# Shared-expert stage: a five-bank PSUM ring for gate/up products with stage-wide progress counters, and a later slot for the low-row split

A Trainium2 kernel in raw Bass, reviewed for correctness before it was run.

## The reference

~~~python
import numpy as np
import jax
import jax.numpy as jnp
def _softmax(x, axis=-1):
    return jax.nn.softmax(x, axis=axis)
def _gelu(x):
    return jax.nn.gelu(x, approximate=True)
def _silu(x):
    return jax.nn.silu(x)
def _sigmoid(x):
    return jax.nn.sigmoid(x)
def _layernorm(x, axis=-1, eps=1e-05):
    m = jnp.mean(x, axis=axis, keepdims=True)
    v = jnp.var(x, axis=axis, keepdims=True)
    return (x - m) / jnp.sqrt(v + eps)
def _scatter_add(tgt, idx, src, axis=0):
    return tgt.at[idx].add(src)
def _segment_sum(src, seg, n):
    return jax.ops.segment_sum(src, seg, n)
kernel_name = 'mk_seq_preln_d2_jaxref_r4_5d5b9b'
def setup_inputs(seed: int=0):
    np.random.seed(seed)
    _w = jnp.asarray
    def _L0_attn_setup():
        import jax, jax.numpy as jnp
        import numpy as np
        EMB = 256
        HEADS = 16
        WINDOW = 128
        key = jax.random.key(seed)
        ks = jax.random.split(key, 9)
        B, N = (2, 512)
        s = 0.02
        f32 = jnp.float32
        return {'x': jax.random.normal(ks[0], (B, N, EMB), dtype=f32), 'Wq': jax.random.normal(ks[1], (EMB, EMB), dtype=f32) * s, 'bq': jnp.zeros((EMB,), dtype=f32), 'Wk': jax.random.normal(ks[2], (EMB, EMB), dtype=f32) * s, 'bk': jnp.zeros((EMB,), dtype=f32), 'Wv': jax.random.normal(ks[3], (EMB, EMB), dtype=f32) * s, 'bv': jnp.zeros((EMB,), dtype=f32), 'Wp': jax.random.normal(ks[4], (EMB, EMB), dtype=f32) * s, 'bp': jnp.zeros((EMB,), dtype=f32)}
    _L0_attn_in = _L0_attn_setup()
    def _L0_ffn_setup():
        import jax, jax.numpy as jnp
        import numpy as np
        B, T, D = (4, 1024, 256)
        E = 8
        TOP_K = 2
        FFN = 768
        HALF = FFN // 2
        def _kaiming_uniform(key, shape, fan_in):
            bound = 1.0 / np.sqrt(fan_in)
            return jax.random.uniform(key, shape, jnp.float32, -bound, bound)
        key = jax.random.key(seed)
        ks = jax.random.split(key, 7)
        x = jax.random.normal(ks[0], (B, T, D), jnp.float32)
        gate_w = _kaiming_uniform(ks[1], (E, D), D) * 0.01
        w_up = _kaiming_uniform(ks[2], (E, FFN, D), D)
        w_down = _kaiming_uniform(ks[3], (E, D, HALF), HALF)
        sg_gate = _kaiming_uniform(ks[4], (HALF, D), D)
        sg_up = _kaiming_uniform(ks[5], (HALF, D), D)
        sg_down = _kaiming_uniform(ks[6], (D, HALF), HALF)
        return {'x': x, 'gate_w': gate_w, 'w_up': w_up, 'w_down': w_down, 'sg_gate': sg_gate, 'sg_up': sg_up, 'sg_down': sg_down}
    _L0_ffn_in = _L0_ffn_setup()
    def _L1_attn_setup():
        import jax, jax.numpy as jnp
        import numpy as np
        B, S, H, HS, BLK = (4, 1024, 16, 256, 64)
        D = HS // H
        key = jax.random.key(seed)
        ks = jax.random.split(key, 7)
        s = np.float32(1.0 / np.sqrt(HS))
        return {'hidden_states': jax.random.normal(ks[0], (B, S, HS), jnp.float32), 'Wq': jax.random.normal(ks[1], (HS, HS), jnp.float32) * s, 'bq': jax.random.normal(ks[2], (HS,), jnp.float32) * s, 'Wk': jax.random.normal(ks[3], (HS, HS), jnp.float32) * s, 'bk': jax.random.normal(ks[4], (HS,), jnp.float32) * s, 'Wv': jax.random.normal(ks[5], (HS, HS), jnp.float32) * s, 'bv': jax.random.normal(ks[6], (HS,), jnp.float32) * s}
    _L1_attn_in = _L1_attn_setup()
    def _L1_ffn_setup():
        import jax, jax.numpy as jnp
        import numpy as np
        THRESH_FACTOR = 0.7
        def ternary_quantize(w):
            delta = THRESH_FACTOR * jnp.mean(jnp.abs(w))
            return jnp.where(w > delta, 1.0, jnp.where(w < -delta, -1.0, 0.0)).astype(w.dtype)
        key = jax.random.key(seed)
        k1, k2, k3 = jax.random.split(key, 3)
        B, S, D_IN, D_OUT = (8, 1024, 256, 256)
        inp = {'input': jax.random.normal(k1, (B, S, D_IN), dtype=jnp.float32), 'weight': jax.random.normal(k2, (D_OUT, D_IN), dtype=jnp.float32) * (1.0 / np.sqrt(D_IN)), 'alpha': jnp.ones((1,), dtype=jnp.float32), 'bias': jax.random.normal(k3, (D_OUT,), dtype=jnp.float32) * (1.0 / np.sqrt(D_IN))}
        return inp
    _L1_ffn_in = _L1_ffn_setup()
    _d = {'L0_attn_x': _L0_attn_in['x'], 'L0_attn_Wq': _L0_attn_in['Wq'], 'L0_attn_bq': _L0_attn_in['bq'], 'L0_attn_Wk': _L0_attn_in['Wk'], 'L0_attn_bk': _L0_attn_in['bk'], 'L0_attn_Wv': _L0_attn_in['Wv'], 'L0_attn_bv': _L0_attn_in['bv'], 'L0_attn_Wp': _L0_attn_in['Wp'], 'L0_attn_bp': _L0_attn_in['bp'], 'L0_ffn_gate_w': _L0_ffn_in['gate_w'], 'L0_ffn_w_up': _L0_ffn_in['w_up'], 'L0_ffn_w_down': _L0_ffn_in['w_down'], 'L0_ffn_sg_gate': _L0_ffn_in['sg_gate'], 'L0_ffn_sg_up': _L0_ffn_in['sg_up'], 'L0_ffn_sg_down': _L0_ffn_in['sg_down'], 'L1_attn_Wq': _L1_attn_in['Wq'], 'L1_attn_bq': _L1_attn_in['bq'], 'L1_attn_Wk': _L1_attn_in['Wk'], 'L1_attn_bk': _L1_attn_in['bk'], 'L1_attn_Wv': _L1_attn_in['Wv'], 'L1_attn_bv': _L1_attn_in['bv'], 'L1_ffn_weight': _L1_ffn_in['weight'], 'L1_ffn_alpha': _L1_ffn_in['alpha'], 'L1_ffn_bias': _L1_ffn_in['bias']}
    _x0 = _d['L0_attn_x']
    _d['L0_attn_x'] = jax.random.normal(jax.random.fold_in(jax.random.key(seed), 1), (8, 1024, 256), dtype=_x0.dtype)
    del _x0
    return _d
def reference(L0_attn_x, L0_attn_Wq, L0_attn_bq, L0_attn_Wk, L0_attn_bk, L0_attn_Wv, L0_attn_bv, L0_attn_Wp, L0_attn_bp, L0_ffn_gate_w, L0_ffn_w_up, L0_ffn_w_down, L0_ffn_sg_gate, L0_ffn_sg_up, L0_ffn_sg_down, L1_attn_Wq, L1_attn_bq, L1_attn_Wk, L1_attn_bk, L1_attn_Wv, L1_attn_bv, L1_ffn_weight, L1_ffn_alpha, L1_ffn_bias):
    def _L0_attn_ref(x, Wq, bq, Wk, bk, Wv, bv, Wp, bp):
        import jax, jax.numpy as jnp
        import numpy as np
        EMB = 256
        HEADS = 16
        WINDOW = 128
        B, N, E = x.shape
        H = HEADS
        d = E // H
        def proj(W, b):
            y = jnp.einsum('bne,fe->bnf', x, W) + b
            return y.reshape(B, N, H, d).transpose(0, 2, 1, 3)
        q = proj(Wq, bq)
        k = proj(Wk, bk)
        v = proj(Wv, bv)
        energy = jnp.einsum('bhqd,bhkd->bhqk', q, k)
        idx = jnp.arange(N)
        out_of_window = jnp.abs(idx[:, None] - idx[None, :]) > WINDOW
        fmin = jnp.finfo(jnp.float32).min
        energy = jnp.where(out_of_window, fmin, energy)
        scaling = jnp.sqrt(jnp.float32(E))
        att = jax.nn.softmax(energy / scaling, axis=-1)
        out = jnp.einsum('bhqk,bhkd->bhqd', att, v)
        out = out.transpose(0, 2, 1, 3).reshape(B, N, E)
        return jnp.einsum('bne,fe->bnf', out, Wp) + bp
    def _L0_ffn_ref(x, gate_w, w_up, w_down, sg_gate, sg_up, sg_down):
        import jax, jax.numpy as jnp
        import numpy as np
        B, T, D = (4, 1024, 256)
        E = 8
        TOP_K = 2
        FFN = 768
        HALF = FFN // 2
        def _kaiming_uniform(key, shape, fan_in):
            bound = 1.0 / np.sqrt(fan_in)
            return jax.random.uniform(key, shape, jnp.float32, -bound, bound)
        b, t, d = x.shape
        xf = x.reshape(b * t, d)
        N = xf.shape[0]
        logits = xf @ gate_w.T
        topk_logits, topk_idx = jax.lax.top_k(logits, TOP_K)
        topk_w = jax.nn.softmax(topk_logits.astype(jnp.float32), axis=-1).astype(x.dtype)
        comb = jnp.zeros((N, E), x.dtype).at[jnp.arange(N)[:, None], topk_idx].add(topk_w)
        wg = w_up[:, :HALF, :]
        wu = w_up[:, HALF:, :]
        out = jnp.zeros_like(xf)
        for e in range(E):
            g = xf @ wg[e].T
            u = xf @ wu[e].T
            y = jax.nn.silu(g) * u @ w_down[e].T
            out = out + comb[:, e:e + 1] * y
        shared = jax.nn.silu(xf @ sg_gate.T) * (xf @ sg_up.T) @ sg_down.T
        return (shared + out).reshape(b, t, d)
    def _L1_attn_ref(hidden_states, Wq, bq, Wk, bk, Wv, bv):
        import jax, jax.numpy as jnp
        import numpy as np
        B, S, H, HS, BLK = (4, 1024, 16, 256, 64)
        D = HS // H
        b, m, _ = hidden_states.shape
        h, d, wm = (H, D, BLK)
        wn = wm
        nb = m // wm
        scale = np.float32(1.0 / np.sqrt(d))
        def heads(x):
            return x.reshape(b, m, h, d).transpose(0, 2, 1, 3)
        q = heads(hidden_states @ Wq.T + bq)
        k = heads(hidden_states @ Wk.T + bk)
        v = heads(hidden_states @ Wv.T + bv)
        qb = q.reshape(b, h, nb, wm, d)
        kb = k.reshape(b, h, nb, wn, d)
        vb = v.reshape(b, h, nb, wn, d)
        def attend(qx, kx, vx):
            scores = jnp.einsum('bhqd,bhkd->bhqk', qx, kx) * scale
            return jnp.einsum('bhqk,bhkd->bhqd', jax.nn.softmax(scores, axis=-1), vx)
        first_ctx = attend(qb[:, :, 0], k, v)[:, :, None]
        k2 = jnp.concatenate([kb[:, :, 0], kb[:, :, 1], kb[:, :, 2], kb[:, :, -1]], axis=2)
        v2 = jnp.concatenate([vb[:, :, 0], vb[:, :, 1], vb[:, :, 2], vb[:, :, -1]], axis=2)
        second_ctx = attend(qb[:, :, 1], k2, v2)[:, :, None]
        exp_k = jnp.concatenate([kb[:, :, 1:-3], kb[:, :, 2:-2], kb[:, :, 3:-1]], axis=3)
        exp_v = jnp.concatenate([vb[:, :, 1:-3], vb[:, :, 2:-2], vb[:, :, 3:-1]], axis=3)
        mq = qb[:, :, 2:-2]
        inner = jnp.einsum('bhlqd,bhlkd->bhlqk', mq, exp_k) * scale
        first_band = jnp.einsum('bhlqd,bhkd->bhlqk', mq, kb[:, :, 0]) * scale
        last_band = jnp.einsum('bhlqd,bhkd->bhlqk', mq, kb[:, :, -1]) * scale
        band = jnp.concatenate([first_band, inner, last_band], axis=-1)
        aw = jax.nn.softmax(band, axis=-1)
        mid_ctx = jnp.einsum('bhlqk,bhlkd->bhlqd', aw[..., wn:4 * wn], exp_v)
        mid_ctx = mid_ctx + jnp.einsum('bhlqk,bhkd->bhlqd', aw[..., :wn], vb[:, :, 0])
        mid_ctx = mid_ctx + jnp.einsum('bhlqk,bhkd->bhlqd', aw[..., -wn:], vb[:, :, -1])
        k3 = jnp.concatenate([kb[:, :, 0], kb[:, :, -3], kb[:, :, -2], kb[:, :, -1]], axis=2)
        v3 = jnp.concatenate([vb[:, :, 0], vb[:, :, -3], vb[:, :, -2], vb[:, :, -1]], axis=2)
        second_last_ctx = attend(qb[:, :, -2], k3, v3)[:, :, None]
        last_ctx = attend(qb[:, :, -1], k, v)[:, :, None]
        ctx = jnp.concatenate([first_ctx, second_ctx, mid_ctx, second_last_ctx, last_ctx], axis=2)
        return ctx.reshape(b, h, m, d).transpose(0, 2, 1, 3).reshape(b, m, h * d)
    def _L1_ffn_ref(input, weight, alpha, bias):
        import jax, jax.numpy as jnp
        import numpy as np
        THRESH_FACTOR = 0.7
        def ternary_quantize(w):
            delta = THRESH_FACTOR * jnp.mean(jnp.abs(w))
            return jnp.where(w > delta, 1.0, jnp.where(w < -delta, -1.0, 0.0)).astype(w.dtype)
        w_ternary = ternary_quantize(weight)
        w_eff = w_ternary * alpha
        out = jnp.einsum('bsd,od->bso', input, w_eff) + bias
        return out
    x = L0_attn_x
    x = x + _L0_attn_ref(_layernorm(x, axis=-1), L0_attn_Wq, L0_attn_bq, L0_attn_Wk, L0_attn_bk, L0_attn_Wv, L0_attn_bv, L0_attn_Wp, L0_attn_bp)
    x = x + _L0_ffn_ref(_layernorm(x, axis=-1), L0_ffn_gate_w, L0_ffn_w_up, L0_ffn_w_down, L0_ffn_sg_gate, L0_ffn_sg_up, L0_ffn_sg_down)
    x = x + _L1_attn_ref(_layernorm(x, axis=-1), L1_attn_Wq, L1_attn_bq, L1_attn_Wk, L1_attn_bk, L1_attn_Wv, L1_attn_bv)
    x = x + _L1_ffn_ref(_layernorm(x, axis=-1), L1_ffn_weight, L1_ffn_alpha, L1_ffn_bias)
    return x
_drawn_inputs = setup_inputs
def setup_inputs(seed=0):
    import zlib
    import numpy as np
    out = dict(_drawn_inputs(seed))
    spreads = {'L0_attn_bq': (0.0, 0.8),
     'L0_attn_bk': (0.0, 0.8),
     'L0_attn_bv': (0.0, 0.1),
     'L0_attn_bp': (0.0, 0.1)}
    factors = {'L0_attn_Wq': 8.0,
     'L0_attn_Wk': 8.0,
     'L0_attn_Wv': 5.86,
     'L1_attn_bq': 8.0,
     'L1_attn_bk': 8.0,
     'L1_ffn_bias': 8.0}
    for name, (base, spread) in spreads.items():
        noise = np.random.default_rng([zlib.crc32(name.encode()), seed]).standard_normal(out[name].shape)
        drawn = base * np.exp(spread * noise) if base else spread * noise
        out[name] = jnp.asarray(drawn.astype(out[name].dtype))
    for name, factor in factors.items():
        out[name] = (out[name] * factor).astype(out[name].dtype)
    return out
~~~

## The kernel before

This version passed the check below.

Parts that the change does not touch are left out, as marked.

~~~python
from contextlib import ExitStack
import numpy as np
import concourse.bass as bass
from concourse import mybir
ALU = mybir.AluOpType
ACT = mybir.ActivationFunctionType
AXX = mybir.AxisListType.X
F32 = mybir.dt.float32
F16 = mybir.dt.float16
BF16 = mybir.dt.bfloat16
U32 = mybir.dt.uint32
P = 128
B, N, D = 8, 1024, 256
T = B * N
NT = T // P
TB = N // P
CH = 512
NC = T // CH
TC = CH // P
EC = D // P
H, DH = 16, 16
HG = 4
VW = DH + 1
TK = 3 * DH
E = 8
F = 384
FC = F // P
EPS = 1e-5
SL = 256
NJ = (2 * T + E * (SL - 1)) // SL
XR = 3
GX = 3
RS = T + SL
GR = 4
YR = 4
XS = 256.0
WS = 256.0
PS = 1.0 / (XS * WS)
QS = 16.0
MROW = 32768.0
AS = 64.0
SHS = 4096.0
HS = 64.0
YS = 1.0 / (HS * WS)
NEG = -1e30
# ... lines 46 to 54 left out
class Epoch:
    def __init__(self, nc):
        self.nc, self.ctx, self.taken = nc, ExitStack(), []
    def named(self, tag):
        def sem(name):
            return self.also(self.ctx.enter_context(self.nc.semaphore(f"{tag}_{name}")))
# ... lines 61 to 70 left out
class Stats:
    def __init__(self, nc, ctx, sem, tag, mean, rstd):
        self.st = ctx.enter_context(nc.sbuf_tensor(f"{tag}_st", [P, NT, 6], F32))
        self.tmp = ctx.enter_context(nc.sbuf_tensor(f"{tag}_tmp", [P, 6, NT], F32))
# ... lines 75 to 97 left out
def stage_project(nc, epoch, tag, x_res, ident, w_in, b_in, qx, kx, vx, x_dram=None, y2=None, done=None):
    merging = y2 is not None
    with ExitStack() as ctx:
        def sb(n, shape, dt):
            return ctx.enter_context(nc.sbuf_tensor(f"{tag}_{n}", shape, dt))
# ... lines 103 to 115 left out
        pt = [ctx.enter_context(nc.psum_tensor(f"{tag}_pt{e}", [P, CH], F32)) for e in range(EC)]
        pqk = [ctx.enter_context(nc.psum_tensor(f"{tag}_pqk{m}", [P, CH], F32)) for m in range(4)]
        pv = [ctx.enter_context(nc.psum_tensor(f"{tag}_pv{m}", [P, 2, D], F32)) for m in range(2)]
# ... lines 119 to 262 left out
        def _(act):
# ... lines 264 to 269 left out
            def norm(c):
# ... lines 271 to 274 left out
                for t in range(TC):
                    act.activation(xn[:, k, t, :], x_res[:, c * TC + t, :], ACT.Identity, bias=shift[:, k, t:t + 1],
                                   scale=rstd[:, k, t:t + 1]).then_inc(normed, 1)
            def high(c):
                if c >= 2:
                    act.wait_ge(v_ready, 2 * (c - 1))
                for e in range(EC):
                    act.wait_ge(turned, EC * c + e + 1)
                    act.activation(xh[:, c % 2, e, :], pt[e][:, :], ACT.Copy, scale=XS).then_inc(hi_done, 1)
            def queries_keys(c):
                b, cols = c // 2, slice(c % 2 * CH, c % 2 * CH + CH)
                if b >= 2 and c % 2 == 0:
                    act.wait_ge(qk_stored[b % 2], 128 * (b // 2))
                for m in range(4):
# ... lines 289 to 291 left out
                    act.activation(stg[:, b % 2, m, 0, cols], pqk[m][:, :], ACT.Identity, bias=bqk_s[:, m:m + 1],
                                   scale=QS * PS).then_inc(qk_copied, 1)
                    if c:
                        act.wait_ge(qk_lo, 4 * (c - 1) + m + 1)
                    act.activation(qk32[:, m, :], pqk[m][:, :], ACT.Identity, bias=bqk_s[:, m:m + 1],
                                   scale=QS * PS).then_inc(qk_copied, 1)
            act.wait_ge(s_set, 1)
            root(0)
            norm(0)
            act.wait_ge(s_w, 64)
            for j in range(3):
                act.activation(wh[:, j], w32[:, j], ACT.Copy, scale=WS).then_inc(s_wh, 1)
            high(0)
            root(1)
# ... lines 306 to 314 left out
        def _(pe):
# ... lines 316 to 323 left out
            def products(c):
                k = c % 2
                pe.wait_ge(lo_done, EC * (c + 1))
                for m in range(4):
# ... lines 328 to 332 left out
                    split3(pe, pqk[m][:, :], lambda e: wh[:, j, e, cols], lambda e: wl[:, j, e, cols],
                           lambda e: xh[:, k, e, :], lambda e: xl[:, k, e, :], range(EC)).then_inc(qk_ready, 1)
                for m in range(2):
                    if c:
# ... lines 337 to 378 left out
def stage_attend(nc, epoch, tag, jobs, row_runs, scale, row_mask, const_rows, mrow, ident16, qx, kx, vx, ox, sums, x_res=None, bias_in=None):
# ... lines 380 to 382 left out
    KS = TK + (0 if const_rows is None else 4)
    KR = KS + 1
    LAG = 2 if masked else 1
    SLOTS = LAG + 2
    RING = 3
    K_TURN = 8
    UNITS = B * HG
    assert nj % SLOTS == 0
    with ExitStack() as ctx:
        def sb(n, shape, dt):
            return ctx.enter_context(nc.sbuf_tensor(f"{tag}_{n}", shape, dt))
# ... lines 394 to 404 left out
        psc = [ctx.enter_context(nc.psum_tensor(f"{tag}_psc{s}", [P, CH], F32)) for s in range(RING)]
        pst = [ctx.enter_context(nc.psum_tensor(f"{tag}_pst{s}", [P, CH], F32)) for s in range(RING)]
        po = [ctx.enter_context(nc.psum_tensor(f"{tag}_po{h}", [P, CH], F32)) for h in range(2)]
# ... lines 408 to 421 left out
        N_LOAD = 12
        N_STORE = 5
        N_CUT = sum(len(m) for _, _, m in jobs)
# ... lines 425 to 596 left out
        def _(act):
# ... lines 598 to 609 left out
            def step(cur):
# ... lines 611 to 613 left out
                for s in range(nj):
# ... lines 615 to 617 left out
                    for h in range(4):
# ... lines 619 to 622 left out
                        act.activation(pr[s % SLOTS][:, h // 2, h % 2, 0:width],
                                       pst[prob_slot(u, n) % RING][:, 0:width],
                                       ACT.Exp, scale=scale).then_inc(p_ready, 1)
                    for h in range(2):
                        if last_of[h] + LAG == s:
# ... lines 628 to 744 left out
class Shares:
    def __init__(self, nc, ctx, sem, tag, ox, sums_in):
        self.ox, self.sums_in = ox, sums_in
        self.sums = ctx.enter_context(nc.sbuf_tensor(f"{tag}_sums", [P, N], F32))
        self.rec = ctx.enter_context(nc.sbuf_tensor(f"{tag}_rec", [P, N], F32))
        self.rec_hi = ctx.enter_context(nc.sbuf_tensor(f"{tag}_rec_hi", [P, N], F16))
        self.rec_lo = ctx.enter_context(nc.sbuf_tensor(f"{tag}_rec_lo", [P, N], F16))
        self.spread = ctx.enter_context(nc.sbuf_tensor(f"{tag}_spread", [P, B * EC * P], F16))
# ... lines 753 to 765 left out
    def invert(self, dve, half):
        cols = slice(half * CH, half * CH + CH)
        dve.wait_ge(self.loaded, 16)
        dve.reciprocal(self.rec[:, cols], self.sums[:, cols]).then_inc(self.ready, 1)
    def high(self, act, half):
        cols = slice(half * CH, half * CH + CH)
        act.wait_ge(self.ready, half + 1)
        act.activation(self.rec_hi[:, cols], self.rec[:, cols], ACT.Copy, scale=SHS).then_inc(self.high_done, 1)
    def low(self, dve, half):
        cols = slice(half * CH, half * CH + CH)
        dve.wait_ge(self.high_done, half + 1)
        dve.scalar_tensor_tensor(out=self.rec_lo[:, cols], in0=self.rec[:, cols], scalar=SHS, in1=self.rec_hi[:, cols],
                                 op0=ALU.mult, op1=ALU.subtract).then_inc(self.low_done, 1)
    def over_rows(self, pe, out, c, e):
        if c < 2:
# ... lines 781 to 788 left out
def stage_combine(nc, epoch, tag, x_res, mean, rstd, ox, sums, wp_in):
    with ExitStack() as ctx:
        def sb(n, shape, dt):
            return ctx.enter_context(nc.sbuf_tensor(f"{tag}_{n}", shape, dt))
        sem = epoch.named(tag)
        OR, AR = 4, 3
# ... lines 795 to 801 left out
        pb = [[ctx.enter_context(nc.psum_tensor(f"{tag}_pb{k}{e}", [P, CH], F32)) for e in range(EC)] for k in range(2)]
        py = [[ctx.enter_context(nc.psum_tensor(f"{tag}_py{k}{s}", [P, 2, D], F32)) for s in range(2)] for k in range(2)]
# ... lines 804 to 819 left out
        def _(pe):
# ... lines 821 to 825 left out
            def products(c):
                k, r = c % 2, c % AR
                pe.wait_ge(a_lo, EC * (c + 1))
                for s in range(2):
                    if c >= 2:
                        pe.wait_ge(y_added, 2 * (c - 2) + s + 1)
                    for n in range(2):
                        tok = slice((2 * s + n) * P, (2 * s + n + 1) * P)
                        last = split3(pe, py[k][s][:, n, :], lambda e: ah[:, r, e, tok], lambda e: al[:, r, e, tok],
                                      lambda e: wh[:, e, :], lambda e: wl[:, e, :], range(EC))
                    last.then_inc(y_ready, 1)
            front(0)
            front(1)
# ... lines 839 to 844 left out
        def _(act):
            def high(c):
                for e in range(EC):
                    act.wait_ge(shared, EC * c + e + 1)
                    if c >= AR:
                        act.wait_ge(y_ready, 2 * (c - AR + 1))
                    act.activation(ah[:, c % AR, e, :], att[:, c % 2, e, :], ACT.Copy).then_inc(a_hi, 1)
            for half in range(2):
                shares.high(act, half)
            act.wait_ge(s_w, 16)
            act.activation(wh[:, :, :], w32[:, :, :], ACT.Copy, scale=WS).then_inc(s_wh, 1)
            for c in range(NC):
                high(c)
            stats.root(act)
        @block.gpsimd
        def _(pool):
            def low(c):
                for e in range(EC):
                    pool.wait_ge(a_hi, EC * c + e + 1)
                    if c >= AR:
                        pool.wait_ge(y_ready, 2 * (c - AR + 1))
                    pool.tensor_tensor(al[:, c % AR, e, :], att[:, c % 2, e, :], ah[:, c % AR, e, :], ALU.subtract)\
                        .then_inc(a_lo, 1)
# ... lines 868 to 871 left out
        def _(dve):
# ... lines 873 to 880 left out
            def add(c):
                for s in range(2):
                    dve.wait_ge(y_ready, 2 * c + s + 1)
                    xs = x_res[:, c * TC + 2 * s:c * TC + 2 * s + 2, :]
                    dve.scalar_tensor_tensor(out=xs, in0=py[c % 2][s][:, :, :], scalar=1.0 / (AS * WS), in1=xs,
                                             op0=ALU.mult, op1=ALU.add).then_inc(y_added, 1)
            def statistics(c):
                dve.wait_ge(y_added, 2 * (c + 1))
                for t in range(TC):
                    stats.tile(dve, x_res, c * TC + t)
# ... lines 891 to 895 left out
            dve.scalar_tensor_tensor(out=wl[:, :, :], in0=w32[:, :, :], scalar=WS, in1=wh[:, :, :],
                                     op0=ALU.mult, op1=ALU.subtract).then_inc(s_wl, 1)
            for c in range(NC):
                if c + 2 < NC:
# ... lines 900 to 916 left out
        self.expert_f = sb("tab_expert_f", [P, NJ], F32)
        self.used, self.used_t = sb("tab_used", [P, NJ, 2], F32), sb("tab_used_t", [P, NJ, 2], F32)
        self.spill = sb("tab_spill", [P, NJ, 2], F32)
def stage_route(nc, epoch, done, tag, x_res, mean, rstd, ident, gate_in, up_in, down_in, ew, rt, xs, x_dram, scattered):
    with ExitStack() as ctx:
        def sb(n, shape, dt):
            return ctx.enter_context(nc.sbuf_tensor(f"{tag}_{n}", shape, dt))
        sem = epoch.named(tag)
        NW = 3 * (E + 1)
        w32 = sb("w32", [P, 2, 2 * F], F32)
        g32, gh, gl = sb("g32", [P, EC, E], F32), sb("gh", [P, EC, E], F16), sb("gl", [P, EC, E], F16)
        earlier, ones = sb("earlier", [P, P], F16), sb("ones", [P, P], F16)
        iota8, base8 = sb("iota8", [P, E], F32), sb("base8", [P, E], F32)
        token = sb("token", [P, NT], U32)
        shift = sb("shift", [P, NT], F32)
        xn = sb("xn", [P, TC, D], F32)
        xrow = sb("xrow", [P, XR, TC, 2 * D + 6], F16)
        xt = sb("xt", [P, XR, 2 * EC, CH], F16)
        logit = sb("logit", [P, 2, TC, E], F32)
# ... lines 936 to 950 left out
        sums8 = sb("sums8", [P, E, E], F32)
        gone = [spare[:, 256 + n * NJ * E:256 + (n + 1) * NJ * E].rearrange("p (j e) -> p j e", e=E) for n in range(2)]
        zeros = spare[:, 1500:1500 + 2 * (D + 3)].rearrange("p (t w) -> p t w", t=2)
        tj = [sb(f"tj{n}", [P, NJ], F32) for n in range(6)]
        spill_used = sb("spill_used", [P, NJ, 2], F32)
        pad = sb("pad", [P, E], U32)
        small = ctx.enter_context(nc.psum_tensor(f"{tag}_small", [P, CH], F32))
        pg = small[:, 0:TC * E].rearrange("p (t e) -> p t e", e=E)
        pr = small[:, TC * E:2 * TC * E].rearrange("p (t e) -> p t e", e=E)
        pgu = [ctx.enter_context(nc.psum_tensor(f"{tag}_pgu{f}", [P, 2, SL], F32)) for f in range(FC)]
        py = [ctx.enter_context(nc.psum_tensor(f"{tag}_py{h}", [P, 2, D], F32)) for h in range(2)]
        w_loaded = [sem(f"w_loaded{q}") for q in range(2)]
        g_loaded, w_hi, w_lo, g_hi, g_lo = sem("g_loaded"), sem("w_hi"), sem("w_lo"), sem("g_hi"), sem("g_lo")
        made, cleared = sem("constants_made"), sem("before_cleared")
        row_high, row_low = sem("row_high"), sem("row_low")
        shifted, normed = sem("shifted"), sem("normed")
        turned = [sem(f"turned{r}") for r in range(XR)]
        gated, ranked, routed = sem("gated"), sem("ranked"), sem("routed")
        scattered = [epoch.also(s) for s in scattered]
        gu_ready = [sem(f"gu_ready{f}") for f in range(FC)]
        gate_done = [sem(f"gate_done{f}") for f in range(FC)]
        hid_done = [sem(f"hid_done{f}") for f in range(FC)]
        hid_hi = [sem(f"hid_hi{f}") for f in range(FC)]
        hid_lo = [sem(f"hid_lo{f}") for f in range(FC)]
        y_ready, y_added = [sem(f"y_ready{h}") for h in range(2)], [sem(f"y_added{h}") for h in range(2)]
        x_stored, counted, weighed, table, pads, padded = (sem(n) for n in (
            "x_stored", "counted", "weighed", "table", "pads", "padded"))
        RT = 21
        block = ctx.enter_context(nc.Block())
        def weight_parts(s):
            return range(3 + 2 * s, min(NW, 5 + 2 * s))
        @block.sync
        def _(sp):
            def load(n):
                e, q, _, _ = ew.part(n)
                if n > 1:
                    sp.wait_ge(w_lo, n - 1)
                src = up_in[e][:, q, :] if q < EC else down_in[e].rearrange("p f d -> p (f d)")
                sp.dma_start(w32[:, n % 2, :], src).then_inc(w_loaded[n % 2], 16)
            def store(c):
                for h in range(2):
                    sp.wait_ge(y_added[h], c + 1)
                sp.dma_start(x_dram[c * CH:(c + 1) * CH, :].rearrange("(t p) d -> p t d", p=P),
                             x_res[:, c * TC:(c + 1) * TC, :]).then_inc(x_stored, 16)
            def turn(c):
                r = c % XR
                sp.wait_ge(row_low, c + 1)
                if c >= XR:
                    sp.wait_ge(gu_ready[FC - 1], 2 * (c - XR) + 2)
                for t in range(TC):
                    sp.dma_start_transpose(xt[:, r, :, t * P:(t + 1) * P], xrow[:, r, t, 0:2 * D]).then_inc(turned[r], 16)
            sp.dma_start(g32[:, :, :], gate_in).then_inc(g_loaded, 16)
            for n in range(2):
                load(n)
            turn(0)
            load(2)
            turn(1)
            for s in range(NC + 2):
# ... lines 1009 to 1024 left out
        def _(pool):
# ... lines 1026 to 1039 left out
            done.clear(pool)
            def scatter(c, ts):
                for t in ts:
                    for n in range(2):
                        pool.indirect_dma_start(
                            xs[:, :].bitcast(U32), bass.IndirectOffsetOnAxis(ap=slot[:, c * TC + t, n:n + 1], axis=0),
                            xrow[:, c % XR, t, :].bitcast(U32), None).then_inc(scattered[c % XR], 16)
            def low(s, h):
                pool.wait_ge(hid_hi[0], 2 * s + h + 1)
                pool.tensor_tensor(hl[:, h, 0, :], hid[:, 0, :], hh[:, h, 0, :], ALU.subtract).then_inc(hid_lo[0], 1)
            for s in range(NC):
                pool.wait_ge(routed, (s + 1) * RT)
                pool.wait_ge(row_low, s + 1)
                pool.wait_ge(weighed, s + 1)
                scatter(s, (0, 1))
                low(s, 0)
                scatter(s, (2, 3))
                low(s, 1)
            for r in range(XR):
                pool.wait_ge(scattered[r], len(range(r, NC, XR)) * TC * 2 * 16)
        @block.scalar
        def _(act):
            def weight_hi(n):
                act.wait_ge(w_loaded[n % 2], 16 * (n // 2 + 1))
                act.activation(ew.part(n)[2], w32[:, n % 2, :], ACT.Copy, scale=WS).then_inc(w_hi, 1)
            def row_hi(c):
                if c:
                    act.wait_ge(row_low, c)
                for t in range(TC):
                    ti = c * TC + t
                    act.activation(xn[:, t, :], x_res[:, ti, :], ACT.Identity, bias=shift[:, ti:ti + 1],
                                   scale=rstd[:, ti:ti + 1]).then_inc(normed, 1)
                if c >= XR:
                    act.wait_ge(scattered[c % XR], (c // XR) * TC * 2 * 16)
                    act.wait_ge(turned[c % XR], (c // XR) * TC * 16)
                act.wait_ge(normed, TC * (c + 1))
                act.activation(xrow[:, c % XR, :, 0:D], xn[:, :, :], ACT.Copy, scale=XS).then_inc(row_high, 1)
            def weigh(c):
                act.wait_ge(routed, c * RT + 10)
                act.activation(xrow[:, c % XR, :, 2 * D + 4:2 * D + 6].bitcast(F32), dif[:, c % 2, :].unsqueeze(2),
                               ACT.Tanh, scale=0.5).then_inc(weighed, 1)
            def silu(s, h, f):
                u = 2 * s + h
                act.wait_ge(gu_ready[f], u + 1)
                act.activation(gate[:, f, :], pgu[f][:, 0, :], ACT.Silu, scale=PS).then_inc(gate_done[f], 1)
            def high(s, h, f):
                u = 2 * s + h
                act.wait_ge(hid_done[f], u + 1)
                act.activation(hh[:, h, f, :], hid[:, f, :], ACT.Copy).then_inc(hid_hi[f], 1)
            act.wait_ge(shifted, 1)
            row_hi(0)
            act.wait_ge(g_loaded, 16)
            act.activation(gh[:, :, :], g32[:, :, :], ACT.Copy, scale=WS).then_inc(g_hi, 1)
            row_hi(1)
            for n in range(3):
                weight_hi(n)
            weigh(0)
# ... lines 1097 to 1111 left out
        def _(dve):
            def weight_lo(n):
                dve.wait_ge(w_hi, n + 1)
                dve.scalar_tensor_tensor(out=ew.part(n)[3], in0=w32[:, n % 2, :], scalar=WS, in1=ew.part(n)[2],
                                         op0=ALU.mult, op1=ALU.subtract).then_inc(w_lo, 1)
            def row_lo(c):
                dve.wait_ge(row_high, c + 1)
                dve.scalar_tensor_tensor(out=xrow[:, c % XR, :, D:2 * D], in0=xn[:, :, :], scalar=XS,
                                         in1=xrow[:, c % XR, :, 0:D], op0=ALU.mult, op1=ALU.subtract)\
                   .then_inc(row_low, 1)
            def top2(c):
                b, k, r = c * RT, c % 2, c % XR
                dve.wait_ge(gated, c + 1)
                dve.tensor_scalar(logit[:, k, :, :], pg, PS, None, ALU.mult).then_inc(routed, 1)
                dve.wait_ge(routed, b + 1)
                if c >= 2:
# ... lines 1128 to 1156 left out
                dve.wait_ge(routed, b + 18)
                dve.tensor_tensor(picked[:, k, :, :, :], hot[:, k, :, :, :],
                                  place[:, k, :, :].unsqueeze(2).to_broadcast([P, TC, 2, E]), ALU.mult)\
                   .then_inc(routed, 1)
                dve.wait_ge(routed, b + 19)
                dve.tensor_reduce(slotf[:, k, :, :], picked[:, k, :, :, :], AXX, ALU.add).then_inc(routed, 1)
                dve.wait_ge(routed, b + 20)
                dve.tensor_copy(slot[:, c * TC:(c + 1) * TC, :], slotf[:, k, :, :]).then_inc(routed, 1)
            def hidden(s, h):
                u = 2 * s + h
                for f in range(FC):
                    dve.wait_ge(gate_done[f], u + 1)
                    dve.wait_ge(hid_lo[f], u)
                    dve.scalar_tensor_tensor(out=hid[:, f, :], in0=pgu[f][:, 1, :], scalar=PS * HS,
                                             in1=gate[:, f, :], op0=ALU.mult, op1=ALU.mult).then_inc(hid_done[f], 1)
            def low(s, h):
                for f in range(1, FC):
                    dve.wait_ge(hid_hi[f], 2 * s + h + 1)
                    dve.tensor_tensor(hl[:, h, f, :], hid[:, f, :], hh[:, h, f, :], ALU.subtract).then_inc(hid_lo[f], 1)
            def add_y(s, h):
                dve.wait_ge(y_ready[h], s + 1)
                xr = x_res[:, s * TC + 2 * h:s * TC + 2 * h + 2, :]
                dve.scalar_tensor_tensor(out=xr, in0=py[h][:, :, :], scalar=YS, in1=xr,
                                         op0=ALU.mult, op1=ALU.add).then_inc(y_added[h], 1)
            def table_of_tiles():
                def step(n):
                    dve.wait_ge(table, n)
                dve.wait_ge(counted, 1)
# ... lines 1185 to 1188 left out
                dve.tensor_tensor(over[:, :, :], cnt[:, :].unsqueeze(2).to_broadcast([P, E, T // SL]),
                                  m256[:, :].unsqueeze(1).to_broadcast([P, E, T // SL]), ALU.is_gt).then_inc(table, 1)
                step(2)
                dve.tensor_reduce(tiles[:, :], over[:, :, :], AXX, ALU.add).then_inc(table, 1)
                step(3)
                dve.tensor_tensor(sums8[:, :, :], upto8[:, :, :], tiles[:, :].unsqueeze(1).to_broadcast([P, E, E]),
                                  ALU.mult).then_inc(table, 1)
                dve.tensor_scalar(skip8[:, :], tiles[:, :], -float(SL), float(RS), ALU.mult, ALU.add).then_inc(table, 1)
                step(5)
                dve.tensor_reduce(ends[:, :], sums8[:, :, :], AXX, ALU.add).then_inc(table, 1)
# ... lines 1199 to 1217 left out
                dve.scalar_tensor_tensor(out=local, in0=expert, scalar=float(RS), in1=start,
                                         op0=ALU.mult, op1=ALU.subtract).then_inc(table, 1)
                dve.tensor_scalar(rt.expert_f[:, :], expert, float(E - 1), None, ALU.min).then_inc(table, 1)
                dve.scalar_tensor_tensor(out=skipped, in0=expert, scalar=float(E), in1=start,
# ... lines 1222 to 1240 left out
            dve.scalar_tensor_tensor(out=gl[:, :, :], in0=g32[:, :, :], scalar=WS, in1=gh[:, :, :],
                                     op0=ALU.mult, op1=ALU.subtract).then_inc(g_lo, 1)
            row_lo(1)
            for n in range(3):
                weight_lo(n)
            dve.wait_ge(made, 12)
            dve.wait_ge(cleared, 1)
            top2(0)
            for s in range(NC):
                slots(s)
                hidden(s, 0)
                if s > 0:
                    add_y(s - 1, 1)
                low(s, 0)
                if s + 2 < NC:
                    row_lo(s + 2)
                if s + 1 < NC:
                    top2(s + 1)
                else:
                    table_of_tiles()
                hidden(s, 1)
                for n in weight_parts(s):
                    weight_lo(n)
                low(s, 1)
                add_y(s, 0)
            add_y(NC - 1, 1)
            dve.wait_ge(table, 24)
        @block.tensor
        def _(pe):
            def gates(c):
                r = c % XR
                pe.wait_ge(turned[r], (c // XR + 1) * TC * 16)
                if c > 0:
                    pe.wait_ge(routed, (c - 1) * RT + 18)
# ... lines 1275 to 1282 left out
                pe.matmul(pr, earlier[:, :], hit[:, k, :, :], start=True, stop=False)
                for d in range(1, TC):
                    pe.matmul(pr[:, d:TC, :], ones[:, :], hit[:, k, 0:TC - d, :], start=False, stop=False)
                pe.matmul(pr, ones[:, :], before[:, k, :].unsqueeze(1).to_broadcast([P, TC, E]),
                          start=False, stop=True).then_inc(ranked, 1)
            def counts():
                pe.wait_ge(routed, NC * RT)
                pe.matmul(pg[:, 0, :], ones[:, :], before[:, NC % 2, :], start=True, stop=True).then_inc(counted, 1)
            def up(s, h):
                u, r, cols = 2 * s + h, s % XR, slice(h * SL, (h + 1) * SL)
                for f in range(FC):
                    pe.wait_ge(hid_done[f], u)
                    for n, f0 in ((0, f * P), (1, F + f * P)):
                        last = split3(pe, pgu[f][:, n, :], lambda a: ew.uh[:, E, a, f0:f0 + P],
                                      lambda a: ew.ul[:, E, a, f0:f0 + P], lambda a: xt[:, r, a, cols],
                                      lambda a: xt[:, r, EC + a, cols], range(EC))
                    last.then_inc(gu_ready[f], 1)
            def down(s, h):
                u = 2 * s + h
                pe.wait_ge(y_added[h], s)
                for f in range(FC):
                    pe.wait_ge(hid_lo[f], u + 1)
                for t in range(2):
                    tok = slice(t * P, (t + 1) * P)
                    last = split3(pe, py[h][:, t, :], lambda f: hh[:, h, f, tok], lambda f: hl[:, h, f, tok],
                                  lambda f: ew.dh[:, E, f, :], lambda f: ew.dl[:, E, f, :], range(FC))
                last.then_inc(y_ready[h], 1)
            pe.wait_ge(g_lo, 1)
            gates(0)
# ... lines 1312 to 1328 left out
def stage_routed(nc, epoch, done, tag, x_res, ident, ew, rt, xs, y2, x_dram, scattered):
    with ExitStack() as ctx:
        def sb(n, shape, dt):
            return ctx.enter_context(nc.sbuf_tensor(f"{tag}_{n}", shape, dt))
# ... lines 1333 to 1343 left out
        pgu = [ctx.enter_context(nc.psum_tensor(f"{tag}_pgu{f}", [P, 2, SL], F32)) for f in range(FC)]
        py = [ctx.enter_context(nc.psum_tensor(f"{tag}_py{k}", [P, 2, D], F32)) for k in range(2)]
# ... lines 1346 to 1356 left out
        AD = 8
        block = ctx.enter_context(nc.Block())
        @block.sync
        def _(sp):
            for j in range(NJ):
                row = sp.value_load(rt.row[0:1, j:j + 1], min_val=0, max_val=E * RS - SL)
                if j >= GX:
                    sp.wait_ge(gu_ready[FC - 1], j - GX + 1)
                sp.dma_start_transpose(xt[:, j % GX, :, :], xs[bass.ds(row, SL), 0:2 * D]).then_inc(x_turned[j % GX], 16)
                if j >= GR:
                    sp.wait_ge(addressed, AD * (j - GR + 1))
# ... lines 1368 to 1379 left out
        def _(pool):
            def low(j):
                for f in range(FC):
                    pool.wait_ge(hid_hi[f], j + 1)
                    pool.tensor_tensor(hl[:, j % 2, f, :], hid[:, f, :], hh[:, j % 2, f, :], ALU.subtract)\
                        .then_inc(hid_lo[f], 1)
            def scatter(j):
                g = j % GR
# ... lines 1388 to 1402 left out
        def _(act):
            def silu(j, f):
                act.wait_ge(gu_ready[f], j + 1)
                act.activation(gate[:, f, :], pgu[f][:, 0, :], ACT.Silu, scale=PS).then_inc(gate_done[f], 1)
            def high(j, f):
                act.wait_ge(hid_done[f], j + 1)
                act.activation(hh[:, j % 2, f, :], hid[:, f, :], ACT.Copy).then_inc(hid_hi[f], 1)
            def copy_y(j):
                g = j % GR
                act.wait_ge(y_ready, j + 1)
                if j >= GR:
                    act.wait_ge(scattered[g], (j // GR) * 2 * 16)
# ... lines 1415 to 1429 left out
        def _(dve):
# ... lines 1431 to 1452 left out
            def hidden(j):
                for f in range(FC):
                    dve.wait_ge(gate_done[f], j + 1)
                    dve.wait_ge(hid_lo[f], j)
                    dve.scalar_tensor_tensor(out=hid[:, f, :], in0=pgu[f][:, 1, :], scalar=PS * HS,
                                             in1=gate[:, f, :], op0=ALU.mult, op1=ALU.mult).then_inc(hid_done[f], 1)
            for j in range(NJ):
                hidden(j)
                address(j)
        @block.tensor
        def _(pe):
            def up(j, expert, fs):
                g = j % GX
                pe.wait_ge(x_turned[g], 16 * (j // GX + 1))
                def part(w, a, f0):
                    return w[:, bass.ds(expert, 1), a, f0:f0 + P].rearrange("p e f -> p (e f)")
                for f in fs:
                    pe.wait_ge(hid_done[f], j)
                    for n, f0 in ((0, f * P), (1, F + f * P)):
                        last = split3(pe, pgu[f][:, n, :], lambda a: part(ew.uh, a, f0), lambda a: part(ew.ul, a, f0),
                                      lambda a: xt[:, g, a, :], lambda a: xt[:, g, EC + a, :], range(EC))
                    last.then_inc(gu_ready[f], 1)
            def down(j, expert):
                k = j % 2
# ... lines 1477 to 1480 left out
                for f in range(FC):
                    pe.wait_ge(hid_lo[f], j + 1)
                for t in range(2):
                    tok = slice(t * P, (t + 1) * P)
                    last = split3(pe, py[k][:, t, :], lambda f: hh[:, k, f, tok], lambda f: hl[:, k, f, tok],
                                  lambda f: part(ew.dh, f), lambda f: part(ew.dl, f), range(FC))
                last.then_inc(y_ready, 1)
            older = None
            for j in range(NJ):
# ... lines 1490 to 1496 left out
def stage_close(nc, epoch, done, tag, x_res, ident, ox, sums_in, w_in, alpha_in, bias_in, out):
    with ExitStack() as ctx:
        def sb(n, shape, dt):
            return ctx.enter_context(nc.sbuf_tensor(f"{tag}_{n}", shape, dt))
        sem = epoch.named(tag)
        OR = 4
# ... lines 1503 to 1515 left out
        pt = [ctx.enter_context(nc.psum_tensor(f"{tag}_pt{s}", [P, 2, D], F32)) for s in range(2)]
        ps = [ctx.enter_context(nc.psum_tensor(f"{tag}_ps{k}", [P, TC, H], F32)) for k in range(2)]
        pn = [ctx.enter_context(nc.psum_tensor(f"{tag}_pn{e}", [P, CH], F32)) for e in range(EC)]
        py = [ctx.enter_context(nc.psum_tensor(f"{tag}_py{s}", [P, 2, D], F32)) for s in range(2)]
# ... lines 1520 to 1564 left out
        def _(pe):
# ... lines 1566 to 1589 left out
            def product(c):
                k = c % 2
                pe.wait_ge(row_low, EC * (c + 1))
                for s in range(2):
                    if c:
                        pe.wait_ge(y_added, 2 * (c - 1) + s + 1)
                    for n in range(2):
                        tok = slice((2 * s + n) * P, (2 * s + n + 1) * P)
                        for e in range(EC):
                            pe.matmul(py[s][:, n, :], xh[:, k, e, tok], tern[:, e, :], start=(e == 0), stop=False)
                            last = pe.matmul(py[s][:, n, :], xl[:, k, e, tok], tern[:, e, :], start=False, stop=(e == EC - 1))
                    last.then_inc(y_ready, 1)
            turn_heads(0)
            for c in range(-3, NC):
# ... lines 1604 to 1615 left out
        def _(act):
# ... lines 1617 to 1623 left out
            def norm(c):
# ... lines 1625 to 1628 left out
                for t in range(TC):
                    act.activation(xn[:, k, t, :], x_res[:, c * TC + t, :], ACT.Identity, bias=shift[:, k, t:t + 1],
                                   scale=rstd[:, k, t:t + 1]).then_inc(normed, 1)
            def high(c):
                if c >= 2:
                    act.wait_ge(y_ready, 2 * (c - 1))
                for e in range(EC):
                    act.wait_ge(row_turned, EC * c + e + 1)
# ... lines 1637 to 1666 left out
        def _(dve):
# ... lines 1668 to 1703 left out
            def low(c):
                if c >= 2:
                    dve.wait_ge(y_ready, 2 * (c - 1))
                for e in range(EC):
                    dve.wait_ge(row_high, EC * c + e + 1)
                    dve.tensor_tensor(xl[:, c % 2, e, :], pn[e][:, :], xh[:, c % 2, e, :], ALU.subtract)\
                       .then_inc(row_low, 1)
            def add_y(c):
                dve.wait_ge(biased, TC * (c + 1))
                for s in range(2):
                    dve.wait_ge(y_ready, 2 * c + s + 1)
                    xs = x_res[:, c * TC + 2 * s:c * TC + 2 * s + 2, :]
                    dve.scalar_tensor_tensor(out=xs, in0=py[s][:, :, :], scalar=alpha_s[:, 0:1], in1=xs,
# ... lines 1717 to 1725 left out
            def ternary_weights():
# ... lines 1727 to 1732 left out
                dve.wait_ge(prep, 9)
                dve.tensor_tensor(tern[:, :, :], above[:, :, :], neg[:, :, :], ALU.subtract).then_inc(prep, 1)
            dve.memset(eps[:, :], EPS / (XS * XS)).then_inc(s_eps, 1)
            dve.memset(ones[:, :], 1.0).then_inc(prep, 1)
# ... lines 1737 to 1786 left out
def build(nc, x, l0_wqkv, l0_bqk, l0_bv, l0_wp, l0_bp, gate_w, up_w, down_w, l1_wqkv, l1_bqk, l1_bv,
          tern_w, tern_alpha, tern_bias, brows, out):
    qx = nc.dram_tensor("qx", [2, 2 * HG, DH, 2, T], F16, kind="Internal").ap()
    kx = nc.dram_tensor("kx", [2, 2 * HG, DH, 2, T], F16, kind="Internal").ap()
    vx = nc.dram_tensor("vx", [T, H * VW], F32, kind="Internal").ap()
    ox = nc.dram_tensor("ox", [H, DH, T], F32, kind="Internal").ap()
    sums = nc.dram_tensor("sums", [B * H, N], F32, kind="Internal").ap()
    x2 = nc.dram_tensor("x2", [T, D], F32, kind="Internal").ap()
    xs = nc.dram_tensor("xs", [E * RS, 2 * D + 6], F16, kind="Internal").ap()
    y2 = nc.dram_tensor("y2", [2 * T + NJ * SL, D], F32, kind="Internal").ap()
    with ExitStack() as ctx:
        def sb(n, shape, dt):
            return ctx.enter_context(nc.sbuf_tensor(n, shape, dt))
# ... lines 1800 to 1803 left out
        by_route = [ctx.enter_context(nc.semaphore(f"g_scattered{r}")) for r in range(XR)]
        by_routed = [ctx.enter_context(nc.semaphore(f"e_scattered{g}")) for g in range(GR)]
# ... lines 1806 to 1813 left out
        def kept(n, shape, dt):
            return moe.enter_context(nc.sbuf_tensor(n, shape, dt))
# ... lines 1816 to 1832 left out
def kernel(**inputs):
# ... lines 1834 to 1836 left out
    order = np.arange(D).reshape(HG, 2, 2, DH).transpose(0, 2, 3, 1).reshape(D)
    def cols(w):
        return w.T.reshape(-1, P, w.shape[0]).transpose(1, 0, 2)
    def qkv(layer):
# ... lines 1841 to 1858 left out
    args = [nc.dram_tensor(k, v.shape, mybir.dt.from_np(v.dtype), kind="ExternalInput").ap()
            for k, v in arrays.items()]
    out = nc.dram_tensor("out", [T, D], F32, kind="ExternalOutput").ap()
# ... lines 1862 to 1865 left out
~~~

## The change

The routing stage also runs the shared expert, and its gate/up products used one PSUM bank per hidden chunk, so TensorE could not begin the next half until that chunk had been consumed. The change numbers every product with `piece(s, h, f)` and rotates the products over `UR = 5` banks, letting TensorE run up to five pieces ahead of VectorE. The per-chunk semaphores `gu_ready`, `gate_done` and `hid_done` become single counters over pieces, a wait is added in `silu` where the old bank reuse gave the ordering implicitly, and `high` gets a wait on `y_ready[h]`. VectorE also takes `top2(s + 1)` before `row_lo(s + 2)`, so routing starts sooner.

~~~diff
--- before.py
+++ after.py
@@ -922,8 +922,9 @@
         def sb(n, shape, dt):
             return ctx.enter_context(nc.sbuf_tensor(f"{tag}_{n}", shape, dt))
         sem = epoch.named(tag)
         NW = 3 * (E + 1)
+        UR = 5
         w32 = sb("w32", [P, 2, 2 * F], F32)
         g32, gh, gl = sb("g32", [P, EC, E], F32), sb("gh", [P, EC, E], F16), sb("gl", [P, EC, E], F16)
         earlier, ones = sb("earlier", [P, P], F16), sb("ones", [P, P], F16)
         iota8, base8 = sb("iota8", [P, E], F32), sb("base8", [P, E], F32)
@@ -956,9 +957,9 @@
         pad = sb("pad", [P, E], U32)
         small = ctx.enter_context(nc.psum_tensor(f"{tag}_small", [P, CH], F32))
         pg = small[:, 0:TC * E].rearrange("p (t e) -> p t e", e=E)
         pr = small[:, TC * E:2 * TC * E].rearrange("p (t e) -> p t e", e=E)
-        pgu = [ctx.enter_context(nc.psum_tensor(f"{tag}_pgu{f}", [P, 2, SL], F32)) for f in range(FC)]
+        pgu = [ctx.enter_context(nc.psum_tensor(f"{tag}_pgu{r}", [P, 2, SL], F32)) for r in range(UR)]
         py = [ctx.enter_context(nc.psum_tensor(f"{tag}_py{h}", [P, 2, D], F32)) for h in range(2)]
         w_loaded = [sem(f"w_loaded{q}") for q in range(2)]
         g_loaded, w_hi, w_lo, g_hi, g_lo = sem("g_loaded"), sem("w_hi"), sem("w_lo"), sem("g_hi"), sem("g_lo")
         made, cleared = sem("constants_made"), sem("before_cleared")
@@ -966,18 +967,18 @@
         shifted, normed = sem("shifted"), sem("normed")
         turned = [sem(f"turned{r}") for r in range(XR)]
         gated, ranked, routed = sem("gated"), sem("ranked"), sem("routed")
         scattered = [epoch.also(s) for s in scattered]
-        gu_ready = [sem(f"gu_ready{f}") for f in range(FC)]
-        gate_done = [sem(f"gate_done{f}") for f in range(FC)]
-        hid_done = [sem(f"hid_done{f}") for f in range(FC)]
+        gu_ready, gate_done, hid_done = sem("gu_ready"), sem("gate_done"), sem("hid_done")
         hid_hi = [sem(f"hid_hi{f}") for f in range(FC)]
         hid_lo = [sem(f"hid_lo{f}") for f in range(FC)]
         y_ready, y_added = [sem(f"y_ready{h}") for h in range(2)], [sem(f"y_added{h}") for h in range(2)]
         x_stored, counted, weighed, table, pads, padded = (sem(n) for n in (
             "x_stored", "counted", "weighed", "table", "pads", "padded"))
         RT = 21
         block = ctx.enter_context(nc.Block())
+        def piece(s, h, f):
+            return FC * (2 * s + h) + f
         def weight_parts(s):
             return range(3 + 2 * s, min(NW, 5 + 2 * s))
         @block.sync
         def _(sp):
@@ -995,9 +996,9 @@
             def turn(c):
                 r = c % XR
                 sp.wait_ge(row_low, c + 1)
                 if c >= XR:
-                    sp.wait_ge(gu_ready[FC - 1], 2 * (c - XR) + 2)
+                    sp.wait_ge(gu_ready, piece(c - XR, 1, FC - 1) + 1)
                 for t in range(TC):
                     sp.dma_start_transpose(xt[:, r, :, t * P:(t + 1) * P], xrow[:, r, t, 0:2 * D]).then_inc(turned[r], 16)
             sp.dma_start(g32[:, :, :], gate_in).then_inc(g_loaded, 16)
             for n in range(2):
@@ -1045,9 +1046,10 @@
                             xs[:, :].bitcast(U32), bass.IndirectOffsetOnAxis(ap=slot[:, c * TC + t, n:n + 1], axis=0),
                             xrow[:, c % XR, t, :].bitcast(U32), None).then_inc(scattered[c % XR], 16)
             def low(s, h):
                 pool.wait_ge(hid_hi[0], 2 * s + h + 1)
-                pool.tensor_tensor(hl[:, h, 0, :], hid[:, 0, :], hh[:, h, 0, :], ALU.subtract).then_inc(hid_lo[0], 1)
+                pool.tensor_tensor(hl[:, h, 0, :], hid[:, 0, :], hh[:, h, 0, :], ALU.subtract)\
+                    .then_inc(hid_lo[0], 1)
             for s in range(NC):
                 pool.wait_ge(routed, (s + 1) * RT)
                 pool.wait_ge(row_low, s + 1)
                 pool.wait_ge(weighed, s + 1)
@@ -1078,14 +1080,16 @@
                 act.wait_ge(routed, c * RT + 10)
                 act.activation(xrow[:, c % XR, :, 2 * D + 4:2 * D + 6].bitcast(F32), dif[:, c % 2, :].unsqueeze(2),
                                ACT.Tanh, scale=0.5).then_inc(weighed, 1)
             def silu(s, h, f):
-                u = 2 * s + h
-                act.wait_ge(gu_ready[f], u + 1)
-                act.activation(gate[:, f, :], pgu[f][:, 0, :], ACT.Silu, scale=PS).then_inc(gate_done[f], 1)
+                n = piece(s, h, f)
+                act.wait_ge(gu_ready, n + 1)
+                after(act, hid_done, n - FC + 1)
+                act.activation(gate[:, f, :], pgu[n % UR][:, 0, :], ACT.Silu, scale=PS).then_inc(gate_done, 1)
             def high(s, h, f):
-                u = 2 * s + h
-                act.wait_ge(hid_done[f], u + 1)
+                n = piece(s, h, f)
+                act.wait_ge(hid_done, n + 1)
+                after(act, y_ready[h], s)
                 act.activation(hh[:, h, f, :], hid[:, f, :], ACT.Copy).then_inc(hid_hi[f], 1)
             act.wait_ge(shifted, 1)
             row_hi(0)
             act.wait_ge(g_loaded, 16)
@@ -1162,18 +1166,19 @@
                 dve.tensor_reduce(slotf[:, k, :, :], picked[:, k, :, :, :], AXX, ALU.add).then_inc(routed, 1)
                 dve.wait_ge(routed, b + 20)
                 dve.tensor_copy(slot[:, c * TC:(c + 1) * TC, :], slotf[:, k, :, :]).then_inc(routed, 1)
             def hidden(s, h):
-                u = 2 * s + h
                 for f in range(FC):
-                    dve.wait_ge(gate_done[f], u + 1)
-                    dve.wait_ge(hid_lo[f], u)
-                    dve.scalar_tensor_tensor(out=hid[:, f, :], in0=pgu[f][:, 1, :], scalar=PS * HS,
-                                             in1=gate[:, f, :], op0=ALU.mult, op1=ALU.mult).then_inc(hid_done[f], 1)
+                    n = piece(s, h, f)
+                    dve.wait_ge(gate_done, n + 1)
+                    after(dve, hid_lo[f], 2 * s + h)
+                    dve.scalar_tensor_tensor(out=hid[:, f, :], in0=pgu[n % UR][:, 1, :], scalar=PS * HS,
+                                             in1=gate[:, f, :], op0=ALU.mult, op1=ALU.mult).then_inc(hid_done, 1)
             def low(s, h):
                 for f in range(1, FC):
                     dve.wait_ge(hid_hi[f], 2 * s + h + 1)
-                    dve.tensor_tensor(hl[:, h, f, :], hid[:, f, :], hh[:, h, f, :], ALU.subtract).then_inc(hid_lo[f], 1)
+                    dve.tensor_tensor(hl[:, h, f, :], hid[:, f, :], hh[:, h, f, :], ALU.subtract)\
+                       .then_inc(hid_lo[f], 1)
             def add_y(s, h):
                 dve.wait_ge(y_ready[h], s + 1)
                 xr = x_res[:, s * TC + 2 * h:s * TC + 2 * h + 2, :]
                 dve.scalar_tensor_tensor(out=xr, in0=py[h][:, :, :], scalar=YS, in1=xr,
@@ -1251,14 +1256,14 @@
                 hidden(s, 0)
                 if s > 0:
                     add_y(s - 1, 1)
                 low(s, 0)
-                if s + 2 < NC:
-                    row_lo(s + 2)
                 if s + 1 < NC:
                     top2(s + 1)
                 else:
                     table_of_tiles()
+                if s + 2 < NC:
+                    row_lo(s + 2)
                 hidden(s, 1)
                 for n in weight_parts(s):
                     weight_lo(n)
                 low(s, 1)
@@ -1288,16 +1293,17 @@
             def counts():
                 pe.wait_ge(routed, NC * RT)
                 pe.matmul(pg[:, 0, :], ones[:, :], before[:, NC % 2, :], start=True, stop=True).then_inc(counted, 1)
             def up(s, h):
-                u, r, cols = 2 * s + h, s % XR, slice(h * SL, (h + 1) * SL)
+                r, cols = s % XR, slice(h * SL, (h + 1) * SL)
                 for f in range(FC):
-                    pe.wait_ge(hid_done[f], u)
+                    k = piece(s, h, f)
+                    after(pe, hid_done, k - UR + 1)
                     for n, f0 in ((0, f * P), (1, F + f * P)):
-                        last = split3(pe, pgu[f][:, n, :], lambda a: ew.uh[:, E, a, f0:f0 + P],
+                        last = split3(pe, pgu[k % UR][:, n, :], lambda a: ew.uh[:, E, a, f0:f0 + P],
                                       lambda a: ew.ul[:, E, a, f0:f0 + P], lambda a: xt[:, r, a, cols],
                                       lambda a: xt[:, r, EC + a, cols], range(EC))
-                    last.then_inc(gu_ready[f], 1)
+                    last.then_inc(gu_ready, 1)
             def down(s, h):
                 u = 2 * s + h
                 pe.wait_ge(y_added[h], s)
                 for f in range(FC):
~~~

## The check

The check is the build for the chip, then a run in the instruction-level simulator with its race detector on. The run must end, and the outputs must be finite and agree with the reference within bounds. The ways it can end:

A. it passes
B. a data race: two accesses to the same memory (SBUF, PSUM or DRAM) that nothing orders, a PSUM bank conflict among them
C. a semaphore race: a wait that different increments can meet, or an increment or clear that is not ordered with a wait and can change what the wait sees
D. deadlock or hang: instructions wait on each other for ever, whether the build finds the cycle, the simulator stops, or the run times out
E. NaN or inf turns up in an output or on the way
F. wrong values: finite, but they differ from the reference by more than the check allows
G. a read of memory that was never written or still holds another tile's data, or an access out of bounds
H. the build refuses the kernel: no space, an operand or instruction that the hardware rules do not allow, or a check of the builder such as low-precision accumulation
I. the chip stops the program with an error

## The review, before the run

**PSUM space.** `small` is [128, 512] fp32, one bank. Each `pgu` is 2×256 fp32, one bank, times five. Each `py` is one bank, times two. The total is 8, exactly the eight 2 KiB banks that the Trainium skill's "PSUM — Partial Sum Buffer" page gives per partition. `stage_project` already takes 2+4+2 = 8, so no PSUM tensor persists across stages.

**Bank reuse.** Piece k overwrites piece k−5. `after(pe, hid_done, k - UR + 1)` asks for k−4 completions, so pieces 0..k−5 are finished. Piece 5 waits for 1 and piece 4 needs nothing. `hidden` waits `gate_done >= n + 1`, so ACT's read of half 0 precedes DVE's read of half 1, and both precede the PE rewrite. The two accumulation groups in a bank run one after the other, as before.

**`gate`, one slot per f.** `silu` of piece n overwrites what `hidden` read at n−3. PE used to imply this ordering. Now `after(act, hid_done, n - FC + 1)` demands n−2 completions, which is exact.

**`hid`.** `after(dve, hid_lo[f], 2 * s + h)` waits for the previous half's `low`, which itself waited on `hid_hi[f]`. Both readers are finished.

**`hh` and `hl`.** `high(s, h, f)` waits `y_ready[h] >= s`, so `down(s-1, h)` has finished reading. `low` inherits this through `hid_hi`. The wait cannot add a cycle: DVE already passes `add_y(s-1, h)`, which needs the same count, before `hidden(s, h)`.

**`xt`.** `turn(c)` waits for `piece(c - 3, 1, 2) + 1` = 6(c−3)+6, which is every product of chunk c−3.

**Counters.** `gu_ready` is raised only by PE, `gate_done` only by ACT and `hid_done` only by DVE. Visible `up` and `hidden` go through f in order, so totals identify pieces. This also needs the left-out ACT and PE loops to visit halves in order, which the old dependency chain makes natural.

**Deadlock.** PE's new wait (piece k−5) is weaker than the old one (k−3). ACT's new `silu` wait equals what `gu_ready` used to imply.

**Moved `row_lo(s + 2)`.** `top2(s + 1)` needs `gates(s + 1)`, which needs `turn(s + 1)`, which needs `row_lo(s + 1)` from the previous trip (for s = 0, from before the loop). Only `turn(s+2)`, `row_hi(s+3)` and `scatter(s+2)` use the moved result. If SP stalls at `turn(s+2)` and so delays weight loads, `top2(s+1)` still needs nothing past `high(s,0)` on ACT, because `gates(s+1)` already had to precede anything dependent on `hidden(s,1)`.

The old code also ran `top2(15)` at s = 14 with no `row_lo(s + 2)` in front, so `top2(s + 1)` takes no ordering from that call. `row_lo` remains guarded by `row_high`, and `row_hi` waits for the old scatter and transpose of that `xrow` slot. `xn` is protected by `row_low >= c`.

**Names and shapes.** The removed `u` is no longer used in `silu`, `high`, `hidden` or `up`; `down` keeps its own. The lambdas run at once inside `split3`. No SBUF is added and six semaphores fewer are taken. The arithmetic is unchanged, so numerics stay put.

**Least trust.** `after` is called in the new code but defined nowhere in view, and the visible code writes its conditional waits by hand. The diff adds nothing above line 922, so it must already exist, most likely beside `split3` in lines 46–54, and must skip counts ≤ 0 (`n - FC + 1` starts at −2). If it is missing, or a left-out line still indexes `gu_ready[...]`, the build stops. The unseen ACT and PE loop order comes second.

Chances: A 81%, B 4%, C 1%, D 5%, E 1%, F 2%, G 1%, H 5%, I 0%.

Forecast: A

## The result

The version passed the check. It also gave the right result on a Trainium2 chip.

## Why

The run shows that the version as a whole builds, ends and agrees with the reference. Which line keeps which place safe is read from the code; no variant with a line removed was run.

**The PSUM ring.** Piece k goes to `pgu[k % UR]`, last used by piece k−5. TensorE first runs `after(pe, hid_done, k - UR + 1)`, which asks for k−4 completions, so pieces 0 to k−5 are finished. For piece 5 that is one completion, piece 0.

`hidden` reads half 1 only after `dve.wait_ge(gate_done, n + 1)`. One `hid_done` increment therefore vouches for both ACT's read of half 0 and VectorE's read of half 1. A count lower by one could let TensorE write a bank still being read (not run).

**The `gate` buffer.** It still has three slots while PSUM has five, so its reuse needs a count of its own. In the old code, TensorE waited `hid_done[f] >= u` before refilling the bank, so `gu_ready[f]` implied that the old `gate[:, f, :]` had been read. In the new code, `gu_ready >= n + 1` implies, through the wait in `up`, only n−4 completions, that is pieces through n−5.

The slot's last reader is piece n−3. The new line `after(act, hid_done, n - FC + 1)` asks for n−2 completions, which is exactly through piece n−3. Without it, nothing in the visible `silu` orders its write after that read. `high` on the same engine waits for the same `hid_done`, so a race would follow only if the left-out ACT loop does not run the previous half's `high` first (not run).

**`hid`, `hh` and `hl`.** `after(dve, hid_lo[f], 2 * s + h)` keeps `hidden` from overwriting `hid` before the earlier `low`. That `low` itself waited for ACT's copy through `hid_hi[f]`.

For `hh`, `after(act, y_ready[h], s)` waits for `down(s-1, h)`. VectorE already runs `add_y(s-1, h)` before `hidden(s, h)`, and `high` waits for that `hidden`, so the ordering existed transitively. The new wait states it directly and adds no cycle.

**Merged counters.** A single counter identifies a piece only if its increments come in piece order, which one engine working through the pieces in order gives. TensorE alone raises `gu_ready`, ACT alone `gate_done` and VectorE alone `hid_done`. The visible loops in `up` and `hidden` take f in order.

Every wait on these counters also had to change units. `turn(c)` now waits for `piece(c - XR, 1, FC - 1) + 1`, which is 6(c−3)+6. The old `2 * (c - XR) + 2` on the merged counter would have asked for too few products to cover `xt` by itself. Here `row_low` would still have covered them, since VectorE runs `row_lo(c)` after `hidden(c-2, 0)`, which needs later products (not run).

**The moved `row_lo(s + 2)`.** `top2(s + 1)` waits for `gated`, whose source `gates(s + 1)` waits for `turned` of chunk s+1. That transpose needs `row_lo(s + 1)`, which VectorE ran one trip earlier, or before the loop when s is 0. The moved call produces only chunk s+2, so in the visible waits `top2(s + 1)` needs nothing that now stands behind it.

**Space.** One bank for `small`, five for `pgu` and two for `py` make eight. A sixth ring bank would not fit with them.

**Not settled.** The body of `after` and the ACT and TensorE loop orders are in left-out lines. The pass shows only that they work together with these counts. Nothing shown says whether the ring or the later `row_lo` made the kernel faster.

## On a chip

The check was a simulated run with the race detector on, while the PSUM page of the Trainium skill says that two engines meeting in one bank and quadrant on the chip give an error status and can give wrong data, so real timing is a separate test. This version did give the right result on a Trainium2 chip; how many runs that covers, and how long they took, is not shown.

## The review in hindsight

The forecast was right. The step that decided it was taking each buffer's own depth separately: five banks for `pgu` gave n−5 as the previous user, but three slots for `gate` gave n−3, and the review matched each against its own wait. It saw that "PE used to imply this ordering" and checked that the replacement count, n−2, "is exact".

The bank total of eight and the change of units in `turn` were also worked out with numbers, and both agree with the pass.

One step could not be closed from the printed code alone. On the moved `row_lo`, the sentence ending "`gates(s+1)` already had to precede anything dependent on `hidden(s,1)`" does follow from VectorE's visible loop, where `top2(s + 1)` stands before `hidden(s, 1)`; what else the left-out TensorE and ACT loops put ahead of those gates is not shown. The visible chain from `top2(s + 1)` through `gated`, `turned` and `row_low` back to the previous trip was enough for the visible waits. The doubt about `after` was fair, since its definition is left out; the pass answers it.

## What to carry to other kernels

When one buffer in a chain gets a deeper ring, look at every neighbour that kept its old depth: a wait that used to cover it by implication may now allow more run-ahead than it has slots, as with `gate` here. Compute each reuse wait from that buffer's own slot count. When per-slot semaphores are merged into one counter, confirm that one engine raises it in piece order and convert every wait to the new units, including those on other engines such as the DMA queue. Recount the PSUM banks against eight.
